# Layer-0 FFN hidden bias: from one 128-row matmul per half to two 64-row matmuls on separate row groups

A Trainium2 kernel in raw Bass, reviewed for correctness before it was run.

## The reference

~~~python
import numpy as np
import jax
import jax.numpy as jnp
def _softmax(x, axis=-1):
    return jax.nn.softmax(x, axis=axis)
def _gelu(x):
    return jax.nn.gelu(x, approximate=True)
def _silu(x):
    return jax.nn.silu(x)
def _sigmoid(x):
    return jax.nn.sigmoid(x)
def _layernorm(x, axis=-1, eps=1e-05):
    m = jnp.mean(x, axis=axis, keepdims=True)
    v = jnp.var(x, axis=axis, keepdims=True)
    return (x - m) / jnp.sqrt(v + eps)
def _scatter_add(tgt, idx, src, axis=0):
    return tgt.at[idx].add(src)
def _segment_sum(src, seg, n):
    return jax.ops.segment_sum(src, seg, n)
kernel_name = 'mk_flamingo_gated_d2_seqx_r4_975273'
def setup_inputs(seed: int=0):
    np.random.seed(seed)
    _w = jnp.asarray
    def _rec_inputs():
        import jax
        import jax.numpy as jnp
        _rk = jax.random.key(seed)
        x = -0.0003929 + 0.9999 * jax.random.normal(jax.random.fold_in(_rk, 1), (2, 1024, 256), jnp.float32)
        _lenS = 1024 - jax.random.randint(jax.random.fold_in(_rk, 7), (2,), 0, max(1, 1024 // 4) + 1, jnp.int32)
        _lenS2 = 77 - jax.random.randint(jax.random.fold_in(_rk, 8), (2,), 0, max(1, 77 // 4) + 1, jnp.int32)
        _ctx_512P = jax.random.normal(jax.random.fold_in(_rk, 11), (2, 16, 128), jnp.float32)
        _ctx_512c = jax.random.dirichlet(jax.random.fold_in(_rk, 511), 0.3 * jnp.ones((16,), jnp.float32), (2, 77))
        _ctx_512t = jnp.einsum('bsk,bkd->bsd', _ctx_512c, _ctx_512P)
        _ctx_512t = _ctx_512t * jax.lax.rsqrt(jnp.mean(jnp.square(_ctx_512t)) + 1e-12) * 0.953939
        ctx_512 = 4.13588e-05 + 0.999923 * (_ctx_512t + 0.3 * jax.random.normal(jax.random.fold_in(_rk, 611), (2, 77, 128), jnp.float32))
        _g = jax.random.normal(jax.random.fold_in(_rk, 9001), (2, 2), jnp.float32)
        _g = jnp.sign(_g) * jnp.maximum(jnp.abs(_g), 1.0) + (_g == 0) * 1.0
        g_xattn = _g[0]
        g_ffn = _g[1]
        return (x, ctx_512, g_xattn, g_ffn)
    x, ctx_512, g_xattn, g_ffn = _rec_inputs()
    def _L0_xattn_setup():
        import jax, jax.numpy as jnp
        import numpy as np
        B, LQ, LK = (8, 512, 512)
        QD, KD, VD = (256, 128, 128)
        key = jax.random.key(seed)
        ks = jax.random.split(key, 9)
        s = 0.02
        return {'query': jax.random.normal(ks[0], (B, LQ, QD), jnp.float32), 'key': jax.random.normal(ks[1], (B, LK, KD), jnp.float32), 'value': jax.random.normal(ks[2], (B, LK, VD), jnp.float32), 'Wq': jax.random.normal(ks[3], (QD, QD), jnp.float32) * s, 'bq': jnp.zeros((QD,), jnp.float32), 'Wk': jax.random.normal(ks[4], (KD, QD), jnp.float32) * s, 'bk': jnp.zeros((QD,), jnp.float32), 'Wv': jax.random.normal(ks[5], (VD, QD), jnp.float32) * s, 'bv': jnp.zeros((QD,), jnp.float32)}
    _L0_xattn_all = _L0_xattn_setup()
    _L0_xattn_in = {k: v for k, v in _L0_xattn_all.items() if k in ('Wq', 'bq', 'Wk', 'bk', 'Wv', 'bv')}
    del _L0_xattn_all
    def _L0_ffn_setup():
        import jax, jax.numpy as jnp
        import numpy as np
        MANT_BITS = 8
        _PWL_X = jnp.linspace(-4.0, 4.0, 33, dtype=jnp.float32)
        _PWL_Y = 0.5 * _PWL_X * (1.0 + jax.lax.erf(_PWL_X / jnp.sqrt(jnp.float32(2.0))))
        def float2fix(x, mantissa_bits):
            s = jnp.float32(2.0 ** mantissa_bits)
            q = jnp.round(x * s) / s
            return x + jax.lax.stop_gradient(q - x)
        def pwlin_gelu_basic(x, mantissa_bits_in, mantissa_bits_out):
            xq = float2fix(x, mantissa_bits_in)
            y = jnp.interp(xq, _PWL_X, _PWL_Y)
            y = jnp.where(xq > 4.0, xq, jnp.where(xq < -4.0, jnp.float32(0.0), y))
            return float2fix(y, mantissa_bits_out)
        key = jax.random.key(seed)
        k_x, k_w1, k_b1, k_w2, k_b2 = jax.random.split(key, 5)
        dim, ff_dim = (256, 1024)
        B, S = (32, 128)
        sc1 = 1.0 / np.sqrt(dim)
        sc2 = 1.0 / np.sqrt(ff_dim)
        return {'x': jax.random.normal(k_x, (B, S, dim), dtype=jnp.float32), 'w1': jax.random.uniform(k_w1, (dim, ff_dim), jnp.float32, -sc1, sc1), 'b1': jax.random.uniform(k_b1, (ff_dim,), jnp.float32, -sc1, sc1), 'w2': jax.random.uniform(k_w2, (ff_dim, dim), jnp.float32, -sc2, sc2), 'b2': jax.random.uniform(k_b2, (dim,), jnp.float32, -sc2, sc2)}
    _L0_ffn_all = _L0_ffn_setup()
    _L0_ffn_in = {k: v for k, v in _L0_ffn_all.items() if k in ('w1', 'b1', 'w2', 'b2')}
    del _L0_ffn_all
    def _L1_xattn_setup():
        import jax, jax.numpy as jnp
        import numpy as np
        HEADS = 16
        D_MODEL = 256
        IMG_MODEL = 128
        D_K = D_MODEL // HEADS
        key = jax.random.key(seed)
        ks = jax.random.split(key, 12)
        B, LQ, LKV = (8, 512, 256)
        s_dm = 1.0 / np.sqrt(D_MODEL)
        s_im = 1.0 / np.sqrt(IMG_MODEL)
        return {'q': jax.random.normal(ks[0], (B, LQ, D_MODEL), jnp.float32), 'k': jax.random.normal(ks[1], (B, LKV, IMG_MODEL), jnp.float32), 'v': jax.random.normal(ks[2], (B, LKV, IMG_MODEL), jnp.float32), 'Wq': jax.random.normal(ks[3], (D_MODEL, D_MODEL), jnp.float32) * s_dm, 'bq': jnp.zeros((D_MODEL,), jnp.float32), 'Wk': jax.random.normal(ks[4], (IMG_MODEL, D_MODEL), jnp.float32) * s_im, 'bk': jnp.zeros((D_MODEL,), jnp.float32), 'Wv': jax.random.normal(ks[5], (IMG_MODEL, D_MODEL), jnp.float32) * s_im, 'bv': jnp.zeros((D_MODEL,), jnp.float32), 'Wo': jax.random.normal(ks[6], (D_MODEL, D_MODEL), jnp.float32) * s_dm, 'bo': jnp.zeros((D_MODEL,), jnp.float32)}
    _L1_xattn_all = _L1_xattn_setup()
    _L1_xattn_in = {k: v for k, v in _L1_xattn_all.items() if k in ('Wq', 'bq', 'Wk', 'bk', 'Wv', 'bv', 'Wo', 'bo')}
    del _L1_xattn_all
    def _L1_ffn_setup():
        import math
        import jax, jax.numpy as jnp
        import numpy as np
        K = 2
        CAP_FACTOR = 1.0
        EPS = 1e-09
        key = jax.random.key(seed)
        ks = jax.random.split(key, 6)
        B, S, D, H, E = (4, 512, 256, 1024, 8)
        x = jax.random.normal(ks[0], (B, S, D), jnp.float32)
        wg = jax.random.normal(ks[1], (D, E), jnp.float32) * 0.02
        w1 = jax.random.normal(ks[2], (E, D, H), jnp.float32) * 0.02
        b1 = jnp.zeros((E, H), jnp.float32)
        w2 = jax.random.normal(ks[3], (E, H, D), jnp.float32) * 0.02
        b2 = jnp.zeros((E, D), jnp.float32)
        return {'x': x, 'wg': wg, 'w1': w1, 'b1': b1, 'w2': w2, 'b2': b2}
    _L1_ffn_all = _L1_ffn_setup()
    _L1_ffn_in = {k: v for k, v in _L1_ffn_all.items() if k in ('wg', 'w1', 'b1', 'w2', 'b2')}
    del _L1_ffn_all
    return {'x': x, 'ctx_512': ctx_512, 'g_xattn': g_xattn, 'g_ffn': g_ffn, 'L0_xattn_Wq': _L0_xattn_in['Wq'], 'L0_xattn_bq': _L0_xattn_in['bq'], 'L0_xattn_Wk': _L0_xattn_in['Wk'], 'L0_xattn_bk': _L0_xattn_in['bk'], 'L0_xattn_Wv': _L0_xattn_in['Wv'], 'L0_xattn_bv': _L0_xattn_in['bv'], 'L0_ffn_w1': _L0_ffn_in['w1'], 'L0_ffn_b1': _L0_ffn_in['b1'], 'L0_ffn_w2': _L0_ffn_in['w2'], 'L0_ffn_b2': _L0_ffn_in['b2'], 'L1_xattn_Wq': _L1_xattn_in['Wq'], 'L1_xattn_bq': _L1_xattn_in['bq'], 'L1_xattn_Wk': _L1_xattn_in['Wk'], 'L1_xattn_bk': _L1_xattn_in['bk'], 'L1_xattn_Wv': _L1_xattn_in['Wv'], 'L1_xattn_bv': _L1_xattn_in['bv'], 'L1_xattn_Wo': _L1_xattn_in['Wo'], 'L1_xattn_bo': _L1_xattn_in['bo'], 'L1_ffn_wg': _L1_ffn_in['wg'], 'L1_ffn_w1': _L1_ffn_in['w1'], 'L1_ffn_b1': _L1_ffn_in['b1'], 'L1_ffn_w2': _L1_ffn_in['w2'], 'L1_ffn_b2': _L1_ffn_in['b2']}
def reference(x, ctx_512, g_xattn, g_ffn, L0_xattn_Wq, L0_xattn_bq, L0_xattn_Wk, L0_xattn_bk, L0_xattn_Wv, L0_xattn_bv, L0_ffn_w1, L0_ffn_b1, L0_ffn_w2, L0_ffn_b2, L1_xattn_Wq, L1_xattn_bq, L1_xattn_Wk, L1_xattn_bk, L1_xattn_Wv, L1_xattn_bv, L1_xattn_Wo, L1_xattn_bo, L1_ffn_wg, L1_ffn_w1, L1_ffn_b1, L1_ffn_w2, L1_ffn_b2):
    import jax
    import jax.numpy as jnp
    def _L0_xattn_ref(query, key, value, Wq, bq, Wk, bk, Wv, bv):
        import jax, jax.numpy as jnp
        import numpy as np
        B, LQ, LK = (8, 512, 512)
        QD, KD, VD = (256, 128, 128)
        q = jnp.einsum('bld,de->ble', query, Wq) + bq
        k = jnp.einsum('bld,de->ble', key, Wk) + bk
        v = jnp.einsum('bld,de->ble', value, Wv) + bv
        scores = jnp.einsum('bqe,bke->bqk', q, k)
        attn = jax.nn.softmax(scores, axis=-1)
        out = jnp.einsum('bqk,bke->bqe', attn, v)
        return out
    def _L0_ffn_ref(x, w1, b1, w2, b2):
        import jax, jax.numpy as jnp
        import numpy as np
        MANT_BITS = 8
        _PWL_X = jnp.linspace(-4.0, 4.0, 33, dtype=jnp.float32)
        _PWL_Y = 0.5 * _PWL_X * (1.0 + jax.lax.erf(_PWL_X / jnp.sqrt(jnp.float32(2.0))))
        def float2fix(x, mantissa_bits):
            s = jnp.float32(2.0 ** mantissa_bits)
            q = jnp.round(x * s) / s
            return x + jax.lax.stop_gradient(q - x)
        def pwlin_gelu_basic(x, mantissa_bits_in, mantissa_bits_out):
            xq = float2fix(x, mantissa_bits_in)
            y = jnp.interp(xq, _PWL_X, _PWL_Y)
            y = jnp.where(xq > 4.0, xq, jnp.where(xq < -4.0, jnp.float32(0.0), y))
            return float2fix(y, mantissa_bits_out)
        h = jnp.einsum('bsd,df->bsf', x, w1) + b1
        h = float2fix(h, MANT_BITS)
        h = pwlin_gelu_basic(h, MANT_BITS, MANT_BITS)
        h = float2fix(h, MANT_BITS)
        out = jnp.einsum('bsf,fd->bsd', h, w2) + b2
        return float2fix(out, MANT_BITS)
    def _L1_xattn_ref(q, k, v, Wq, bq, Wk, bk, Wv, bv, Wo, bo):
        import jax, jax.numpy as jnp
        import numpy as np
        HEADS = 16
        D_MODEL = 256
        IMG_MODEL = 128
        D_K = D_MODEL // HEADS
        B, LQ, _ = q.shape
        LKV = k.shape[1]
        qh = (q @ Wq + bq).reshape(B, LQ, HEADS, D_K).transpose(0, 2, 1, 3)
        kh = (k @ Wk + bk).reshape(B, LKV, HEADS, D_K).transpose(0, 2, 1, 3)
        vh = (v @ Wv + bv).reshape(B, LKV, HEADS, D_K).transpose(0, 2, 1, 3)
        scale = 1.0 / np.sqrt(D_K)
        scores = jnp.einsum('bhqd,bhkd->bhqk', qh, kh) * scale
        attn = jax.nn.softmax(scores, axis=-1)
        out = jnp.einsum('bhqk,bhkd->bhqd', attn, vh)
        concat = out.transpose(0, 2, 1, 3).reshape(B, LQ, D_MODEL)
        return concat @ Wo + bo
    def _L1_ffn_ref(x, wg, w1, b1, w2, b2):
        import math
        import jax, jax.numpy as jnp
        import numpy as np
        K = 2
        CAP_FACTOR = 1.0
        EPS = 1e-09
        B, S, D = x.shape
        E = wg.shape[1]
        xt = x.reshape(-1, D)
        N = xt.shape[0]
        cap = int(math.ceil(CAP_FACTOR * K * N / E))
        logits = xt.astype(jnp.float32) @ wg.astype(jnp.float32)
        scores = jax.nn.softmax(logits, axis=-1)
        gvals, gidx = jax.lax.top_k(scores, K)
        gvals = gvals / jnp.clip(gvals.sum(-1, keepdims=True), EPS)
        offset = jnp.zeros((E,), jnp.int32)
        pos_l, keep_l = ([], [])
        for kk in range(K):
            m = jax.nn.one_hot(gidx[:, kk], E, dtype=jnp.int32)
            loc = jnp.cumsum(m, axis=0) - 1 + offset[None, :]
            offset = offset + m.sum(axis=0)
            pos = jnp.take_along_axis(loc, gidx[:, kk:kk + 1], axis=1)[:, 0]
            keep = pos < cap
            pos_l.append(jnp.where(keep, pos, 0))
            keep_l.append(keep)
        pos = jnp.stack(pos_l, axis=1)
        keep = jnp.stack(keep_l, axis=1)
        gvals = gvals * keep
        e_flat = gidx.reshape(-1)
        p_flat = pos.reshape(-1)
        kmask = keep.reshape(-1).astype(x.dtype)
        x_rep = jnp.repeat(xt, K, axis=0)
        disp = jnp.zeros((E, cap, D), x.dtype).at[e_flat, p_flat].add(x_rep * kmask[:, None])
        h = jax.nn.gelu(jnp.einsum('ecd,edh->ech', disp, w1) + b1[:, None, :], approximate=False)
        y = jnp.einsum('ech,ehd->ecd', h, w2) + b2[:, None, :]
        yk = y[e_flat, p_flat]
        w = gvals.reshape(-1).astype(x.dtype)
        out = (yk * w[:, None]).reshape(N, K, D).sum(axis=1)
        return out.reshape(B, S, D)
    x = x + jnp.tanh(g_xattn[0]) * _L0_xattn_ref(_layernorm(x, axis=-1), ctx_512, ctx_512, L0_xattn_Wq, L0_xattn_bq, L0_xattn_Wk, L0_xattn_bk, L0_xattn_Wv, L0_xattn_bv)
    x = x + jnp.tanh(g_ffn[0]) * _L0_ffn_ref(_layernorm(x, axis=-1), L0_ffn_w1, L0_ffn_b1, L0_ffn_w2, L0_ffn_b2)
    x = x + jnp.tanh(g_xattn[1]) * _L1_xattn_ref(_layernorm(x, axis=-1), ctx_512, ctx_512, L1_xattn_Wq, L1_xattn_bq, L1_xattn_Wk, L1_xattn_bk, L1_xattn_Wv, L1_xattn_bv, L1_xattn_Wo, L1_xattn_bo)
    x = x + jnp.tanh(g_ffn[1]) * _L1_ffn_ref(_layernorm(x, axis=-1), L1_ffn_wg, L1_ffn_w1, L1_ffn_b1, L1_ffn_w2, L1_ffn_b2)
    return x
_drawn_inputs = setup_inputs
def setup_inputs(seed=0):
    import zlib
    import numpy as np
    out = dict(_drawn_inputs(seed))
    spreads = {'g_ffn': (-1.0, 0.6),
     'L0_xattn_bq': (0.0, 0.369),
     'L0_xattn_bk': (0.0, 0.8),
     'L0_xattn_bv': (0.0, 0.1),
     'L1_xattn_bq': (0.0, 0.325),
     'L1_xattn_bk': (0.0, 0.8),
     'L1_xattn_bv': (0.0, 0.1),
     'L1_xattn_bo': (0.0, 0.1),
     'L1_ffn_b1': (0.0, 0.477),
     'L1_ffn_b2': (0.0, 0.1)}
    factors = {'L0_ffn_b1': 5.125, 'L0_ffn_b2': 4.05}
    for name, (base, spread) in spreads.items():
        noise = np.random.default_rng([zlib.crc32(name.encode()), seed]).standard_normal(out[name].shape)
        drawn = base * np.exp(spread * noise) if base else spread * noise
        out[name] = jnp.asarray(drawn.astype(out[name].dtype))
    for name, factor in factors.items():
        out[name] = (out[name] * factor).astype(out[name].dtype)
    return out
~~~

## The kernel before

This version passed the check below.

Parts that the change does not touch are left out, as marked.

~~~python
from contextlib import ExitStack
import concourse.bass as bass
from concourse import mybir
F32 = mybir.dt.float32
F32R = mybir.dt.float32r
BF16 = mybir.dt.bfloat16
I32 = mybir.dt.int32
U32 = mybir.dt.uint32
ALU = mybir.AluOpType
ACT = mybir.ActivationFunctionType
AX_X = mybir.AxisListType.X
P = 128
GRID8 = 1.5 * 2.0 ** 15
GRID0 = 1.5 * 2.0 ** 23
STEP = 0.25
STEP_UNITS = 64
LN_EPS = 1e-5
GATE_EPS = 1e-9
ORDER = [0, 1, 2, 3, 5, 6, 7, 8, 4, 9]
ROUNDS = ([(0, c) for c in range(4)] + [(1, c) for c in range(4)]
          + [(2, 0), (2, 1), (2, 2), (3, 0), (2, 3), (3, 1), (3, 2), (3, 3), (3, 4)])
PIECES = [(0, 4), (4, 4), (8, 4), (12, 2), (14, 2)]
APPLY_AT, COLUMNS_AT, TOP_AT = {7: 0, 11: 1, 15: 2}, {1: 0, 4: 1, 8: 2, 12: 3}, {7: 0, 11: 1, 13: 2, 16: 3}
HIGH_AT = [1, 3, 5, 7, 9, 11, 13, 14]
LAG, LAG_B = 3, 4
def bcast(ap, shape):
    return ap.to_broadcast(shape)
def flamingo_gated_two_layers(nc, x, ctx_512, g_xattn, g_ffn,
                              Wq0, bq0, Wk0, bk0, Wv0, bv0, w1_0, b1_0, w2_0, b2_0,
                              Wq1, bq1, Wk1, bk1, Wv1, bv1, Wo1, bo1, wg, w1, b1, w2, b2, out):
    B, S, D = x.shape
    KEYS, CD = ctx_512.shape[1:]
    FF = w1_0.shape[1]
    NE = wg.shape[1]
    TOK = B * S
    NT = TOK // P
    NC = NT // 4
    KD = D // P
    PAIRS = FF // (2 * P)
    HEADS, HD = 16, D // 16
    HH = HEADS // KD
    HK = HH * KEYS
    KP = KEYS + 1
    KJ = -(-HK // P)
    CAP = 2 * TOK // NE
    SLOT_TILES = NE * CAP // P
    NB_PAIRS = NC * PAIRS
    RING = 2 * PAIRS
    BLOCKS = [(0, 0, 2), (0, 2, 2)] + [(e, 0, 4) for e in range(1, NE - 1)] + [(NE - 1, 0, 2), (NE - 1, 2, 2)]
    INPUTS = [(0, 0, 2), (0, 2, 2)] + [(e, 0, 4) for e in range(1, NE)]
    NG = len(BLOCKS) * PAIRS
    NS = 8
# ... lines 53 to 56 left out
    normed_rows = nc.dram_tensor("normed_rows", [TOK, D], F32).ap()
    normed_tiles = normed_rows.rearrange("(t p) d -> p t d", p=P)
    with ExitStack() as ctx:
        def sb(name, shape, dt=F32):
            return ctx.enter_context(nc.sbuf_tensor(name, shape, dt))
        def sem(name):
            return ctx.enter_context(nc.semaphore(name))
# ... lines 64 to 83 left out
        NBR = 4 + 8 + 8 * NE + 8
# ... lines 85 to 106 left out
        PS = ctx.enter_context(nc.psum_tensor("PS", [P, 8, 512], F32))
# ... lines 108 to 148 left out
        KW = take(1, KD, 2, KEYS)
# ... lines 150 to 218 left out
        T = PS[:, 0:2, :]
        H = PS[:, 2:6, :].rearrange("p (s f) n -> p s f n", s=2)
        O = PS[:, 6:8, :].rearrange("p b (t d) -> p (b t) d", d=D)
        SA_pad = [PS[:, 2 + 2 * i, 0:4 * KP].rearrange("p (t n) -> p t n", t=4) for i in range(2)]
        SA = [s[:, :, 0:KEYS] for s in SA_pad]
        ATA = [PS[:, 3 + 2 * i, :] for i in range(2)]
        SC = PS[:, 2:5, :]
# ... lines 226 to 228 left out
        LG = PS[:, 1, 0:4 * NE].rearrange("p (t e) -> p t e", t=4)
# ... lines 230 to 343 left out
        NR = len(ROUNDS)
# ... lines 345 to 351 left out
        def x_ready(eng, stage, c):
# ... lines 353 to 356 left out
            elif stage == 2:
                eng.wait_ge(x2_ready, c + 1)
            else:
                eng.wait_ge(x3_ready, PIECES[c][0] + PIECES[c][1])
        def round_used(eng, r):
            s, c = ROUNDS[r] if r < NR else (4, 0)
            if s == 0:
                eng.wait_ge(a_scores, c + 1)
            elif s == 1:
                eng.wait_ge(hid_ready, PAIRS * (c + 1))
            elif s == 2:
                eng.wait_ge(q_ready, c + 1)
                eng.wait_ge(lgT_ready, c + 1)
            elif s == 3:
                eng.wait_ge(lgT_ready, NC)
            else:
                eng.wait_ge(hid_ready, NB_PAIRS + PAIRS * (r - NR + 1))
        def turns_to(r):
            return sum(1 for q in range(r + 1) if q >= NR or ROUNDS[q][0] != 3)
        def step_of(G):
            n, p = divmod(G, PAIRS)
            e, first, count = BLOCKS[n]
            r = NR + (n if e == 0 else e + 1)
            return e, p, first, count, r
        INPUT_AT = [None, 1] + [PAIRS * (e + 1) - 2 for e in range(1, NE)]
        def sums_in_front(n):
            banks = {b for b in (0, 1) if BLOCKS[n][1] <= 2 * b < BLOCKS[n][1] + BLOCKS[n][2]}
            return max([m + 1 for m in range(n)
                        if banks & {b for b in (0, 1) if BLOCKS[m][1] <= 2 * b < BLOCKS[m][1] + BLOCKS[m][2]}], default=0)
        block = ctx.enter_context(nc.Block())
        N_CTX, N_V0, N_LATER = 2, 4, 9
        PLACES = [(j, h) for j in range(KJ) for h in range(HH) if KEYS * h < min(P * (j + 1), HK) and KEYS * (h + 1) > P * j]
        @block.sync
        def _(sp):
            def later(dst, src):
                sp.dma_start(dst, src).then_inc(setup_loaded, 16)
            def load_x(c):
                sp.dma_start(xr[:, 4 * c:4 * c + 4, :], xf[:, 4 * c:4 * c + 4, :]).then_inc(x_loaded[c], 16)
            def for_v0(dst, src):
                sp.dma_start(dst, src).then_inc(v0_loaded, 16)
            def rows(src):
                return src.rearrange("(r p) -> r p", p=P)
            load_x(0)
            sp.dma_start(wq0_sb, Wq0.rearrange("(k p) e -> p k e", p=P)).then_inc(wq0_loaded, 16)
            load_x(1)
            sp.dma_start(wv1_sb, Wv1).then_inc(v1_loaded, 16)
            for_v0(wv0_sb, Wv0)
            for_v0(bv0_row[0:1, :], bv0.rearrange("(r p) -> r p", r=1))
            for_v0(gates[:, 0:2], g_xattn.partition_broadcast(P))
            for_v0(gates[:, 2:4], g_ffn.partition_broadcast(P))
            load_x(2)
            later(wk1_sb, Wk1)
            later(bias_rows[B1_0 - 4:B1_0 + 4, :], rows(b1_0))
            later(bias_rows[B1 - 4:B1 - 4 + 8 * NE, :], b1.rearrange("e (r p) -> (e r) p", p=P))
            for at_row, src in ((BQ1, bq1), (BK1, bk1), (BV1, bv1), (BO1, bo1)):
                later(bias_rows[at_row - 4:at_row - 2, :], rows(src))
            for row in (0, 32):
                later(b1_rows[row:row + 8, :], rows(b1_0))
            load_x(3)
            def load_unit(u):
                p = u % PAIRS
                a, b = (w1_0, w2_0) if u < PAIRS else (w1[u // PAIRS - 1], w2[u // PAIRS - 1])
                if u >= 2:
                    sp.wait_ge(w_hi_ready, u - 1)
                    sp.wait_ge(w_lo_ready, u - 1)
                dst = w_raw[:, u % 2, :, :, :]
                sp.dma_start(dst[:, 0, :, :],
                             a.rearrange("(k p) f -> p k f", p=P)[:, :, 256 * p:256 * p + 256]
                             ).then_inc(raw_loaded[u % 2], 16)
                sp.dma_start(dst[:, 1, :, :],
                             b[256 * p:256 * p + 256, :].rearrange("(f p) d -> p f d", p=P)
                             ).then_inc(raw_loaded[u % 2], 16)
            def save(d):
                r = round_of(3, d)
                i, n = tiles_of(r)
                sp.wait_ge(x3_ready, i + n)
                sp.dma_start(out_tiles[:, i:i + n, :], xr[:, i:i + n, :]).then_inc(out_init, 16)
                sp.wait_ge(xn_ready, r + 1)
                sp.dma_start(normed_tiles[:, i:i + n, :], xn[:, r % 2, 0:n, :]).then_inc(xn_saved[r % 2], 16)
            load_unit(0)
            load_unit(1)
            for dst, src in ((wq1_raw, Wq1), (wg_raw[:, :, :], wg)):
                sp.dma_start(dst, src.rearrange("(k p) e -> p k e", p=P)).then_inc(query_loaded, 16)
            for dst, src in ((wo[:, :, 0:D], Wo1.rearrange("(k p) e -> p k e", p=P)),
# ... lines 441 to 471 left out
        def _(pool):
# ... lines 473 to 487 left out
            link(pool.affine_select(out=rowmask, in_=rowmask, compare_op=ALU.is_ge, fill=0.0,
                                    base=0, pattern=[[P, KJ], [-KEYS, HH]], channel_multiplier=1))
            pool.affine_select(out=rowmask, in_=rowmask, compare_op=ALU.is_ge, fill=0.0,
                               base=KEYS - 1, pattern=[[-P, KJ], [KEYS, HH]],
                               channel_multiplier=-1).then_inc(consts_made, 1)
            pool.memset(ones_bf[:, :], 1.0).then_inc(consts_made, 1)
            link(pool.memset(tri[:, :], 0.0))
            pool.affine_select(out=tri[:, :], in_=tri[:, :], compare_op=ALU.is_ge, fill=-1.0,
                               base=-1, pattern=[[1, P]], channel_multiplier=-1).then_inc(consts_made, 1)
            link(pool.memset(tri_up[:, :], 0.0))
            pool.affine_select(out=tri_up[:, :], in_=tri_up[:, :], compare_op=ALU.is_ge, fill=1.0,
                               base=-1, pattern=[[1, P]], channel_multiplier=-1).then_inc(consts_made, 1)
            pool.wait_ge(consts_made, 7)
            def power(r):
                pool.wait_ge(var_ready, r + 1)
                n = tiles_of(r)[1]
                pool.tensor_tensor(rstd[:, r % NS, 0:n], ve[:, r % NS, 0:n], minus_half[:, 0:n],
                                   ALU.pow).then_inc(rstd_ready, 1)
            def low_parts(u, a=0, b=2):
                if a == 0:
                    pool.wait_ge(w_hi_ready, u + 1)
                ins = pool.tensor_tensor(w_lo[:, u % RING, a:b, :, :].rearrange("p a b c -> p (a b c)"),
                                         w_raw[:, u % 2, a:b, :, :].rearrange("p a b c -> p (a b c)"),
                                         w_hi[:, u % RING, a:b, :, :].rearrange("p a b c -> p (a b c)").bitcast(F32),
                                         ALU.subtract)
                if b == 2:
                    ins.then_inc(w_lo_ready, 1)
            pool.tensor_tensor(pick_row, bcast(ident[:, 0:8].unsqueeze(2), [P, 8, P]),
                               bcast(ident[:, 32:40].unsqueeze(2), [P, 8, P]), ALU.add).then_inc(pick_ready, 1)
            power(0)
            power(1)
            pool.wait_ge(xn_ready, 2)
            pool.memset(Vblk[:, :, :, 0:P], 0.0).then_inc(vblk_zeroed, 1)
            power(2)
            for c in range(1, NC):
                pool.wait_ge(a_scores, c + 1)
                low_parts(c - 1, 0, 1)
                power(c + 2)
                low_parts(c - 1, 1, 2)
            pool.wait_ge(knot_ready, 1)
            low_parts(NC - 1)
            power(NC + 2)
            power(NC + 3)
            power(2 * NC)
            pool.wait_ge(hT_used, NB_PAIRS)
            flag = dict(allow_small_or_imprecise_dtypes=True)
            pool.iota(iota_e, pattern=[[1, NE]], base=0, channel_multiplier=0, **flag).then_inc(rt_consts, 1)
            pool.iota(tile_of, pattern=[[0, 2], [1, NT]], base=0, channel_multiplier=0, **flag).then_inc(rt_consts, 1)
            pool.iota(places, pattern=[[1, P], [0, 2]], base=0, channel_multiplier=0, **flag).then_inc(rt_consts, 1)
            pool.iota(part1, pattern=[[1, 1]], base=1, channel_multiplier=1, **flag).then_inc(rt_consts, 1)
            link(pool.memset(notfirst, 1.0))
            pool.memset(notfirst[:, :, 0:1], 0.0).then_inc(rt_consts, 1)
            def low_beside(i, t):
                pool.wait_ge(c_max, t + 1)
                low_parts(PAIRS + i)
            power(round_of(2, 1))
# ... lines 544 to 558 left out
            def gather(i):
# ... lines 560 to 565 left out
                for j in range(count):
                    a = 4 * e + first + j
                    pool.indirect_dma_start(xn[:, (NR + i) % 2, j, :], None, normed_rows,
                                            bass.IndirectOffsetOnAxis(ap=src_idx[:, a:a + 1].bitcast(U32), axis=0),
                                            bounds_check=TOK - 1, oob_is_err=False).then_inc(gathered[i % 2][j], 16)
            def scatter(e):
                if e == 0:
# ... lines 573 to 575 left out
                for j in range(4):
                    a = 4 * e + j
                    pool.wait_ge(y_ready, a + 1)
                    pool.indirect_dma_start(out_rows,
                                            bass.IndirectOffsetOnAxis(ap=dst_idx[:, a:a + 1].bitcast(U32), axis=0),
                                            yD[:, e % 2, j, :], None, bounds_check=TOK - 1, oob_is_err=False,
                                            compute_op=ALU.add).then_inc(added, 16)
            for i in range(3):
                gather(i)
# ... lines 585 to 590 left out
        def _(act):
# ... lines 592 to 609 left out
            def high_parts(u):
# ... lines 611 to 613 left out
                if u >= RING:
                    v = u - RING
                    act.wait_ge(hT_used, NB_PAIRS if v < PAIRS else NB_PAIRS + v + 1)
                act.activation(w_hi[:, u % RING, :, :, :].rearrange("p a b c -> p (a b c)"),
                               w_raw[:, u % 2, :, :, :].rearrange("p a b c -> p (a b c)"),
# ... lines 619 to 638 left out
            act.activation(KW, PS[:, 6, 0:KD * 2 * KEYS].rearrange("p (m b k) -> p m b k", m=KD, b=2),
                           ACT.Copy).then_inc(kw_copied, 1)
            act.wait_ge(v0_loaded, 16 * N_V0)
            act.activation(tg[:, :], gates[:, :], ACT.Tanh).then_inc(tanh_ready, 1)
            act.wait_ge(v1_psum, 1)
# ... lines 644 to 684 left out
            def apply(r):
                act.wait_ge(shift_ready, 1 if r < 2 * NC else 2)
                act.wait_ge(tr_ready, turns_to(r - 2))
                c = ROUNDS[r][1]
# ... lines 689 to 704 left out
            def to_grid(g):
# ... lines 706 to 708 left out
                act.activation(aB[:, g % 2, :, :], H[:, g % 2, :, :], ACT.Identity,
                               bias=small[:, 18:19]).then_inc(grid_ready, 1)
            def ffn_output(c):
                act.wait_ge(hT_used, PAIRS * (c + 1))
                act.wait_ge(tr_ready, NC + c + 2)
                act.activation(xn[:, (c + 1) % 2, :, :].bitcast(I32), O, ACT.Copy, scale=256.0).then_inc(o_free, 1)
            def copy_queries(c):
                act.wait_ge(q_ready, c + 1)
                for m in range(KD):
                    act.activation(qT[:, m, :], T[:, m, :], ACT.Identity,
                                   bias=biasT[:, BQ1 + m:BQ1 + m + 1]).then_inc(q_copied, 1)
            act.activation(minus_ident, ident[:, :], ACT.Copy, scale=-1.0).then_inc(minus_ready, 1)
            to_grid(0)
            for g in range(NB_PAIRS + 1):
                r = NC + g // PAIRS + 1
                if g < NB_PAIRS:
# ... lines 725 to 729 left out
                    act.activation(g0B[:, g % 2, :, :], kB[:, g % 2, :, :], ACT.Gelu,
                                   bias=small[:, 16:17]).then_inc(gelu_ready, 1)
                    act.activation(kB[:, g % 2, :, :], kB[:, g % 2, :, :], ACT.Gelu,
                                   bias=small[:, 17:18]).then_inc(gelu_ready, 1)
                    if g + 1 < NB_PAIRS:
                        to_grid(g + 1)
# ... lines 736 to 829 left out
        def _(dve):
# ... lines 831 to 845 left out
            def variances(r, ins):
# ... lines 847 to 853 left out
                dve.tensor_scalar(ve[:, r % NS, 0:n], mv[:, r % NS, 0:n, 1], LN_EPS, None,
                                  ALU.add).then_inc(var_ready, 1)
            def stats(r):
                for i in range(tiles_of(r)[1]):
                    ins = row_stats(r, i)
                variances(r, ins)
            def apply(r):
# ... lines 861 to 866 left out
                for i in range(n):
                    ins = dve.tensor_scalar(xn[:, r % 2, i, :], xr[:, first + i, :],
                                            mv[:, r % NS, i, 0:1], rstd[:, r % NS, i:i + 1],
                                            ALU.subtract, ALU.mult)
                ins.then_inc(xn_ready, 1)
            def x_lo(r):
                dve.wait_ge(xhi_ready, turns_to(r) - NC)
                n = P * tiles_of(r)[1]
                dve.tensor_tensor(xT_lo[:, r % 2, :, 0:n], T[:, :, 0:n], xT_hi[:, r % 2, :, 0:n].bitcast(F32),
                                  ALU.subtract).then_inc(xlo_ready, 1)
            link(dve.memset(small[:, 16:17], -GRID8))
            link(dve.memset(small[:, 17:18], STEP - GRID8))
            link(dve.memset(small[:, 18:19], GRID8))
            link(dve.memset(bias_hl.bitcast(F32), 0.0))
            dve.wait_ge(consts_made, 7)
            stats(0)
            apply(0)
            dve.tensor_reduce(par, headmask.rearrange("p (s h) -> p h s", h=2), AX_X, ALU.add).then_inc(par_ready, 1)
            dve.tensor_copy(Vblk[:, :, :, P:P + HH], bcast(rowmask.unsqueeze(2), [P, KJ, 4, HH]))
            dve.memset(bq_pad.bitcast(F32), 0.0)
            link(dve.memset(ones_hl.bitcast(F32), 0.0))
            dve.tensor_copy(ones_hl[0:1, :], ones_row[0:1, :])
            dve.tensor_copy(ones_hl[32:33, :], ones_row[32:33, :]).then_inc(ones_ready, 1)
            stats(1)
            dve.wait_ge(kw_copied, 1)
            dve.tensor_tensor(bq_hl[32:33], PS[32:33, 5, 0:2 * KEYS].rearrange("p (b k) -> p b k", b=2),
                              bq_hl[32:33].bitcast(F32),
                              ALU.subtract).then_inc(bq_ready, 1)
            apply(1)
            stats(2)
            def split_first_bias():
                dve.wait_ge(setup_loaded, 16 * N_LATER)
                dve.tensor_copy(bias_hl[0:8, :], b1_rows[0:8, :])
                link(dve.tensor_copy(bias_hi[32:40, :], b1_rows[32:40, :]))
                dve.tensor_tensor(bias_hl[32:40, :], b1_rows[32:40, :], bias_hi[32:40, :].bitcast(F32),
                                  ALU.subtract).then_inc(bias_split, 1)
            def split_queries():
                dve.wait_ge(query_loaded, 32)
                link(dve.tensor_copy(wq_hi[:, :, :], wq1_raw))
                dve.tensor_tensor(wq_lo[:, :, :], wq1_raw, wq_hi[:, :, :].bitcast(F32),
                                  ALU.subtract).then_inc(late_split, 1)
            def centre_gate():
                dve.wait_ge(bo_ready, 1)
                dve.scalar_tensor_tensor(out=wg_raw[:, :, :],
                                         in0=bcast(bo_bc[:, D:D + NE].unsqueeze(1), [P, KD, NE]), scalar=-1.0 / D,
                                         in1=wg_raw[:, :, :], op0=ALU.mult, op1=ALU.add).then_inc(wg_ready, 1)
                dve.tensor_scalar(bo_unit[:, :], biasT[:, BO1:BO1 + KD], tg[:, 1:2], None, ALU.mult).then_inc(wg_ready, 1)
            def split_gate():
                dve.wait_ge(wg_ready, 2)
                link(dve.tensor_copy(wg_hi[:, :, :], wg_raw[:, :, :]))
                dve.tensor_tensor(wg_lo[:, :, :], wg_raw[:, :, :], wg_hi[:, :, :].bitcast(F32),
                                  ALU.subtract).then_inc(wg_ready, 1)
            def output_units():
                dve.wait_ge(late_loaded, 48)
                dve.memset(ones_b2.bitcast(F32), 0.0)
                link(dve.tensor_copy(b2_hl, b2_raw))
                for row in (0, 32):
                    dve.tensor_copy(ones_b2[row:row + 1, :], ones_bf[row:row + 1, :])
                dve.tensor_tensor(b2_hl[32:33, :], b2_raw[32:33], b2_hl[32:33, :].bitcast(F32),
                                  ALU.subtract).then_inc(late_split, 1)
                dve.tensor_scalar(tg_unit, tg[:, 2:3], 2.0 ** -8, None, ALU.mult).then_inc(late_split, 1)
            def shifts(r, n):
                dve.wait_ge(rstd_ready, r + n)
                here = slice(r % 4, r % 4 + n)
                at = slice(r % NS, r % NS + n)
                dve.scalar_tensor_tensor(out=shift_by[:, here, :], in0=mv[:, at, :, 0], scalar=-1.0,
                                         in1=rstd[:, at, :], op0=ALU.mult, op1=ALU.mult).then_inc(shift_ready, 1)
            recip_at = []
            def attended(c):
                dve.wait_ge(a_pv, c + 1)
                dve.wait_ge(dve_chain, recip_at[c])
                for i in range(4):
                    t = 4 * c + i
                    dve.scalar_tensor_tensor(out=xr[:, t, :], in0=O[:, i, :], scalar=soft[:, c % 2, 2, i:i + 1],
                                             in1=xr[:, t, :], op0=ALU.mult, op1=ALU.add).then_inc(x1_ready, 1)
            for c in range(NC):
                dve.wait_ge(a_scores, c + 1)
                if c >= 2:
                    dve.wait_ge(a_exp, 4 * (c - 1))
                dve.tensor_reduce(soft[:, c % 2, 0, :], SA[c % 2], AX_X, ALU.max, negate=True).then_inc(a_max, 1)
                if c >= 1:
                    stats(c + 2)
# ... lines 949 to 974 left out
            def interpolate(g):
                k = kB[:, g % 2, :, :]
                dve.wait_ge(gelu_ready, 2 * (g + 1))
                dve.tensor_tensor(k, k, g0B[:, g % 2, :, :], ALU.subtract).then_inc(rise_ready, 1)
                dve.wait_ge(dve_chain, offset_at[g % 2])
                dve.wait_ge(rise_ready, g + 1)
                dve.scalar_tensor_tensor(out=k, in0=k, scalar=256.0 / STEP_UNITS, in1=aB[:, g % 2, :, :].bitcast(I32),
                                         op0=ALU.mult, op1=ALU.mult).then_inc(weighted, 1)
            def quantise(g):
# ... lines 984 to 986 left out
                dve.scalar_tensor_tensor(out=hB[:, g % 2, :, :].bitcast(I32), in0=g0B[:, g % 2, :, :], scalar=256.0,
                                         in1=kB[:, g % 2, :, :], op0=ALU.mult, op1=ALU.add).then_inc(quant_ready, 1)
            def low_half(g):
                dve.wait_ge(hhi_ready, g + 1)
                if g >= 4:
                    dve.wait_ge(hT_used, g - 3)
                dve.scalar_tensor_tensor(out=hT_lo[:, g % 4, :, :], in0=hB[:, g % 2, :, :].bitcast(I32),
                                         scalar=2.0 ** -8, in1=hT_hi[:, g % 4, :, :].bitcast(F32),
                                         op0=ALU.mult, op1=ALU.subtract).then_inc(hlo_ready, 1)
            def ffn_residual(c):
                dve.wait_ge(o_free, c + 1)
                dve.scalar_tensor_tensor(out=xr[:, 4 * c:4 * c + 4, :], in0=xn[:, (c + 1) % 2, :, :].bitcast(I32),
                                         scalar=tg_unit,
                                         in1=xr[:, 4 * c:4 * c + 4, :], op0=ALU.mult,
                                         op1=ALU.add).then_inc(x2_ready, 1)
            def shift(t):
                dve.wait_ge(c_scores, 3 * t + 2)
# ... lines 1004 to 1008 left out
                mx = nmaxC[:, t % 2, :]
                dve.tensor_reduce(mx[:, 12:16], rest, AX_X, ALU.max, negate=True).then_inc(c_max, 1)
                dve.wait_ge(c_scores, 3 * t + 3)
                link(dve.tensor_reduce(mx[:, 0:12].rearrange("p (b h) -> p b h", b=2), big, AX_X, ALU.max,
                                       negate=True))
                dve.tensor_tensor(eC[:, t % 2, 0:12, :].rearrange("p (b h) k -> p b h k", b=2), big,
                                  bcast(mx[:, 0:12].rearrange("p (b h) -> p b h", b=2).unsqueeze(3),
                                        [P, 2, 6, KEYS]), ALU.add).then_inc(c_shift, 1)
                dve.tensor_tensor(eC[:, t % 2, 12:16, :], rest, bcast(mx[:, 12:16].unsqueeze(2), [P, 4, KEYS]),
                                  ALU.add).then_inc(c_shift, 1)
            for g in range(NB_PAIRS + LAG):
                r = NC + g // PAIRS + 1
# ... lines 1021 to 1046 left out
            def normalise(s):
# ... lines 1048 to 1053 left out
                dve.tensor_tensor(conc[:, s % 2, :].rearrange("p (m h d) -> p m h d", m=2, h=HH),
                                  pv[:, :, 0:P].rearrange("p m (h d) -> p m h d", h=HH),
                                  bcast(rc.unsqueeze(3), [P, 2, HH, HD]), ALU.mult).then_inc(c_conc, 1)
            def heads_out(s):
                dve.wait_ge(c_wo, s + 1)
                dve.tensor_tensor(yC[:, s % 2, :], AT1[:, 0:D + NE], bo_bc[:, :], ALU.add).then_inc(c_wofree, 1)
                dve.wait_ge(c_wofree, s + 1)
            def heads_residual(s):
                dve.scalar_tensor_tensor(out=xr[:, s, :], in0=yC[:, s % 2, 0:D], scalar=tg[:, 1:2], in1=xr[:, s, :],
                                         op0=ALU.mult, op1=ALU.add).then_inc(x3_ready, 1)
            def heads_logits(s):
                dve.wait_ge(lg_copied, s // 4 + 1)
                dve.tensor_tensor(logits[:, s, :], yC[:, s % 2, D:D + NE], logits[:, s, :], ALU.add).then_inc(lg_added, 1)
            def rows_logits(c):
                r = round_of(2, c)
# ... lines 1069 to 1152 left out
            link(ins)
            dve.tensor_scalar(ve[:, r4 % NS, 0:n], mv[:, r4 % NS, 0:n, 1], LN_EPS, None, ALU.add).then_inc(var_ready, 1)
            dve.wait_ge(dve_chain, posk_at)
            mark(dve.tensor_scalar(expert_base, posk, float(CAP), 2.0 * SLOT_TILES, ALU.is_ge, ALU.mult))
# ... lines 1157 to 1167 left out
            def rows_hot(part):
                here = slice(4 * part, 4 * part + 4)
                dve.tensor_tensor(onehotB[:, here, :, :], paired(bl[:, 8 * part:8 * part + 8], P),
                                  bcast(places.unsqueeze(1), [P, 4, P, 2]), ALU.is_equal).then_inc(rt_hot, 1)
            dve.tensor_tensor(onehotA, paired(al_b, 32), bcast(places[:, 0:32, :].unsqueeze(1), [P, 16, 32, 2]),
                              ALU.is_equal).then_inc(rt_tile, 1)
# ... lines 1174 to 1186 left out
            link(dve.scalar_tensor_tensor(out=posk, in0=PS[:, 4, 32:64], scalar=float(P), in1=posk,
                                          op0=ALU.mult, op1=ALU.add))
            dve.tensor_scalar(src_idx[:, :], posk, 1.0, -1.0, ALU.max, ALU.add).then_inc(idx_ready, 1)
            link(dve.tensor_scalar(scr_idx, posk, 0.0, 2.0 * TOK, ALU.is_equal, ALU.mult))
            dve.wait_ge(idx_ready, 1)
            dve.tensor_tensor(dst_idx[:, :], src_idx[:, :], scr_idx, ALU.add).then_inc(idx_ready, 1)
            dve.wait_ge(rt_exp, 1)
            link(dve.tensor_reduce(sume, elog, AX_X, ALU.add))
# ... lines 1195 to 1216 left out
            def split_hidden(G):
# ... lines 1218 to 1223 left out
                dve.tensor_tensor(hT_lo[:, k % 4, :, 0:n], gD[:, G % 2, :, 0:n],
                                  hT_hi[:, k % 4, :, 0:n].bitcast(F32), ALU.subtract).then_inc(hlo_ready, 1)
            def low_parts(u):
                dve.wait_ge(w_hi_ready, u + 1)
                dve.tensor_tensor(w_lo[:, u % RING, :, :, :].rearrange("p a b c -> p (a b c)"),
                                  w_raw[:, u % 2, :, :, :].rearrange("p a b c -> p (a b c)"),
                                  w_hi[:, u % RING, :, :, :].rearrange("p a b c -> p (a b c)").bitcast(F32),
                                  ALU.subtract).then_inc(w_lo_ready, 1)
            def expert_out(e, tiles, signal, count):
                dve.wait_ge(signal, count)
# ... lines 1234 to 1237 left out
                dve.tensor_tensor(tD[:, tiles, :], o, bcast(b2e_bc[:, e, :].unsqueeze(1), [P, t, D]),
                                  ALU.add).then_inc(sum_ready, 1)
                dve.wait_ge(sum_ready, w + 1)
                for j in range(tiles.start, tiles.stop):
# ... lines 1242 to 1257 left out
            for G in range(NG + LAG):
                if G < NG:
# ... lines 1260 to 1264 left out
                    if G == 6:
                        dve.wait_ge(rt_slots, 2)
                        link(dve.tensor_copy(slot_gate[:, :], slot_sums[:, 64:96]))
                        link(dve.tensor_tensor(slot_gate[:, :], slot_gate[:, :], slot_sums[:, 32:64], ALU.add))
                        dve.tensor_tensor(slot_gate[:, :], slot_gate[:, :], slot_sums[:, 0:32], ALU.add).then_inc(gates_read, 1)
                    u = 2 * PAIRS + G - LAG - 1
                    if 3 * PAIRS <= u < (NE + 1) * PAIRS:
# ... lines 1272 to 1275 left out
        def _(pe):
            def split_mm(o, lhs, rhs, start, stop, skip=False):
                (lh, ll), (rh, rl) = lhs, rhs
                pe.matmul(o, lh, rh, start=start, stop=False, skip_group_check=skip)
# ... lines 1280 to 1317 left out
            keep_warm(4, 6)
            pe.wait_ge(ctx_loaded, 16 * N_CTX)
            for b in range(2):
                ins = pe.transpose(PS[:, 2, KEYS * b:KEYS * (b + 1)], ctx_sb[0:KEYS, b, :], ident[0:KEYS, 0:KEYS])
# ... lines 1322 to 1416 left out
            transpose_x(1)
            pe.wait_ge(v0_loaded, 16 * N_V0)
            pe.matmul(PS[0:KEYS, 6, :].rearrange("p (b d) -> p b d", b=2), ones_row[0:1, 0:KEYS],
                      bcast(bv0_row[0:1, :].unsqueeze(1), [1, 2, D]), start=True, stop=False, skip_group_check=True)
            for b in range(2):
                ins = pe.matmul(PS[0:KEYS, 6, D * b:D * b + D], ctxT[:, b, :], wv0_sb, start=False, stop=(b == 1),
                                skip_group_check=True)
            ins.then_inc(setup_psum, 1)
            keep_warm(4, 4)
            attend_turn(0)
            pe.wait_ge(setup_loaded, 16 * N_LATER)
            keys(5, wk1_sb)
            pe.transpose(PS[:, 5, 320:320 + NBR - 4], bias_rows[0:NBR - 4, :], ident[0:NBR - 4, 0:NBR - 4]
                         ).then_inc(setup_psum, 1)
            for c in range(1, NC):
                attend_scores(c)
                transpose_x(c + 1)
                attend_values(c - 1)
                attend_turn(c)
            def unit_of(g):
                if g < NB_PAIRS:
                    return g % PAIRS
                e, p = step_of(g - NB_PAIRS)[0:2]
                return (e + 1) * PAIRS + p
            def hidden(g):
                if g < NB_PAIRS:
                    r, first, n = NC + g // PAIRS, 0, 4
                else:
                    _, _, first, n, r = step_of(g - NB_PAIRS)
                    first -= INPUTS[r - NR][1]
                u = unit_of(g)
                pe.wait_ge(xlo_ready, turns_to(r))
                pe.wait_ge(w_lo_ready, u + 1)
                if 2 <= g < NB_PAIRS:
                    pe.wait_ge(grid_ready, g - 1)
                elif g >= NB_PAIRS + 2:
                    pe.wait_ge(e_gelu, 2 * (g - NB_PAIRS - 1))
                if g == 0:
                    pe.wait_ge(bias_split, 1)
                    pe.wait_ge(pick_ready, 1)
                for f in range(2):
                    if g < NB_PAIRS:
                        pe.matmul(H[:, g % 2, f, :].rearrange("p (a b) -> p a b", a=4),
                                  bias_hl, bcast(pick_row[:, 2 * (g % PAIRS) + f, :].unsqueeze(1), [P, 4, P]),
                                  start=True, stop=False)
                    for k in range(KD):
                        w = [a[:, u % RING, 0, k, P * f:P * f + P] for a in (w_hi, w_lo)]
                        ins = split_mm(H[:, g % 2, f, 0:P * n], w, xT(r, k, P * first, P * n), k == 0 and g >= NB_PAIRS,
                                       k == KD - 1)
                ins.then_inc(hid_ready, 1)
            def project(g, only=None):
                u = unit_of(g)
                n, p = divmod(g, PAIRS)
                pe.wait_ge(hlo_ready, g + 1)
                if p == 0 and 0 < n <= NC:
                    pe.wait_ge(o_free, n)
                elif p == 0 and n > NC:
                    pe.wait_ge(sum_ready, sums_in_front(n - NC))
                if p == 0 and g < NB_PAIRS:
                    pe.wait_ge(late_split, 2)
                    for half in range(2):
                        pe.matmul(O[:, 2 * half:2 * half + 2, :], ones_b2, bcast(b2_hl.unsqueeze(1), [33, 2, D]),
                                  start=True, stop=False, skip_group_check=True)
                tile, count = step_of(g - NB_PAIRS)[2:4] if g >= NB_PAIRS else (0, 4)
                alone = g >= NB_PAIRS + NG - PAIRS
                for i in range(tile, tile + count) if only is None else [only]:
                    for f in range(2):
                        a = P * (i - tile)
                        h = [t[:, g % 4, f, a:a + P] for t in (hT_hi, hT_lo)]
                        w = [a[:, u % RING, 1, f, :] for a in (w_hi, w_lo)]
                        first = p == 0 and f == 0 and (i % 2 == 0 or alone) and g >= NB_PAIRS
                        last = p == PAIRS - 1 and f == 1 and (i % 2 == 1 or alone)
                        ins = split_mm(O_last[:, 0, :] if alone and i == 3 else O[:, i, :], h, w, first, last, skip=True)
                    if i == 2 and g == NB_PAIRS + NG - 1:
                        ins.then_inc(half_done, 1)
# ... lines 1492 to 1664 left out
            pe.matmul(PS[:, 5, 0:256].rearrange("p (e s) -> p e s", e=NE)[:, :, 1:2 * NT], tri_up[:, :], shifted,
                      start=False, stop=True).then_inc(rt_rank, 1)
            keep_warm(3, 0)
            pe.wait_ge(rt_sel, 2)
# ... lines 1669 to 1699 left out
_INS = ["x", "ctx_512", "g_xattn", "g_ffn",
# ... lines 1701 to 1705 left out
def kernel(**inputs):
# ... lines 1707 to 1711 left out
    for name in _INS:
        a = np.ascontiguousarray(inputs[name])
        arrays[f"in_{name}"] = a
        args.append(nc.dram_tensor(f"in_{name}", a.shape, mybir.dt.from_np(a.dtype), kind="ExternalInput").ap())
    out = nc.dram_tensor("out", inputs["x"].shape, F32, kind="ExternalOutput").ap()
# ... lines 1717 to 1720 left out
~~~

## The change

The layer-0 FFN bias enters the hidden PSUM banks through a selector matmul over a high and a low part of `b1`. The change keeps a second copy of both parts at partitions 64 and 96 and extends `pick_row` to match. The bias for half f=0 then uses rows 0 to 63 and the bias for half f=1 uses rows 64 to 127. The two 64-row matmuls are issued back to back into different banks, so the array can overlap them and the bias costs about half the time.

~~~diff
--- before.py
+++ after.py
@@ -383,9 +383,9 @@
             banks = {b for b in (0, 1) if BLOCKS[n][1] <= 2 * b < BLOCKS[n][1] + BLOCKS[n][2]}
             return max([m + 1 for m in range(n)
                         if banks & {b for b in (0, 1) if BLOCKS[m][1] <= 2 * b < BLOCKS[m][1] + BLOCKS[m][2]}], default=0)
         block = ctx.enter_context(nc.Block())
-        N_CTX, N_V0, N_LATER = 2, 4, 9
+        N_CTX, N_V0, N_LATER = 2, 4, 11
         PLACES = [(j, h) for j in range(KJ) for h in range(HH) if KEYS * h < min(P * (j + 1), HK) and KEYS * (h + 1) > P * j]
         @block.sync
         def _(sp):
             def later(dst, src):
@@ -409,9 +409,9 @@
             later(bias_rows[B1_0 - 4:B1_0 + 4, :], rows(b1_0))
             later(bias_rows[B1 - 4:B1 - 4 + 8 * NE, :], b1.rearrange("e (r p) -> (e r) p", p=P))
             for at_row, src in ((BQ1, bq1), (BK1, bk1), (BV1, bv1), (BO1, bo1)):
                 later(bias_rows[at_row - 4:at_row - 2, :], rows(src))
-            for row in (0, 32):
+            for row in (0, 32, 64, 96):
                 later(b1_rows[row:row + 8, :], rows(b1_0))
             load_x(3)
             def load_unit(u):
                 p = u % PAIRS
@@ -511,10 +511,12 @@
                                          w_hi[:, u % RING, a:b, :, :].rearrange("p a b c -> p (a b c)").bitcast(F32),
                                          ALU.subtract)
                 if b == 2:
                     ins.then_inc(w_lo_ready, 1)
-            pool.tensor_tensor(pick_row, bcast(ident[:, 0:8].unsqueeze(2), [P, 8, P]),
-                               bcast(ident[:, 32:40].unsqueeze(2), [P, 8, P]), ALU.add).then_inc(pick_ready, 1)
+            pool.tensor_tensor(small[:, 0:8], ident[:, 0:8], ident[:, 32:40], ALU.add)
+            link(pool.tensor_tensor(small[:, 8:16], ident[:, 64:72], ident[:, 96:104], ALU.add))
+            pool.tensor_tensor(pick_row, bcast(small[:, 0:8].unsqueeze(2), [P, 8, P]),
+                               bcast(small[:, 8:16].unsqueeze(2), [P, 8, P]), ALU.add).then_inc(pick_ready, 1)
             power(0)
             power(1)
             pool.wait_ge(xn_ready, 2)
             pool.memset(Vblk[:, :, :, 0:P], 0.0).then_inc(vblk_zeroed, 1)
@@ -895,12 +897,15 @@
             apply(1)
             stats(2)
             def split_first_bias():
                 dve.wait_ge(setup_loaded, 16 * N_LATER)
-                dve.tensor_copy(bias_hl[0:8, :], b1_rows[0:8, :])
-                link(dve.tensor_copy(bias_hi[32:40, :], b1_rows[32:40, :]))
-                dve.tensor_tensor(bias_hl[32:40, :], b1_rows[32:40, :], bias_hi[32:40, :].bitcast(F32),
-                                  ALU.subtract).then_inc(bias_split, 1)
+                for row in (0, 64):
+                    dve.tensor_copy(bias_hl[row:row + 8, :], b1_rows[row:row + 8, :])
+                    ins = dve.tensor_copy(bias_hi[row + 32:row + 40, :], b1_rows[row + 32:row + 40, :])
+                link(ins)
+                for row in (32, 96):
+                    dve.tensor_tensor(bias_hl[row:row + 8, :], b1_rows[row:row + 8, :],
+                                      bias_hi[row:row + 8, :].bitcast(F32), ALU.subtract).then_inc(bias_split, 1)
             def split_queries():
                 dve.wait_ge(query_loaded, 32)
                 link(dve.tensor_copy(wq_hi[:, :, :], wq1_raw))
                 dve.tensor_tensor(wq_lo[:, :, :], wq1_raw, wq_hi[:, :, :].bitcast(F32),
@@ -1451,15 +1456,16 @@
                     pe.wait_ge(grid_ready, g - 1)
                 elif g >= NB_PAIRS + 2:
                     pe.wait_ge(e_gelu, 2 * (g - NB_PAIRS - 1))
                 if g == 0:
-                    pe.wait_ge(bias_split, 1)
+                    pe.wait_ge(bias_split, 2)
                     pe.wait_ge(pick_ready, 1)
+                for f in range(2 if g < NB_PAIRS else 0):
+                    half = slice(64 * f, 64 * f + 64)
+                    pe.matmul(H[:, g % 2, f, :].rearrange("p (a b) -> p a b", a=4),
+                              bias_hl[half, :], bcast(pick_row[half, 2 * (g % PAIRS) + f, :].unsqueeze(1), [64, 4, P]),
+                              start=True, stop=False)
                 for f in range(2):
-                    if g < NB_PAIRS:
-                        pe.matmul(H[:, g % 2, f, :].rearrange("p (a b) -> p a b", a=4),
-                                  bias_hl, bcast(pick_row[:, 2 * (g % PAIRS) + f, :].unsqueeze(1), [P, 4, P]),
-                                  start=True, stop=False)
                     for k in range(KD):
                         w = [a[:, u % RING, 0, k, P * f:P * f + P] for a in (w_hi, w_lo)]
                         ins = split_mm(H[:, g % 2, f, 0:P * n], w, xT(r, k, P * first, P * n), k == 0 and g >= NB_PAIRS,
                                        k == KD - 1)
~~~

## The check

The check is the build for the chip, then a run in the instruction-level simulator with its race detector on. The run must end, and the outputs must be finite and agree with the reference within bounds. The ways it can end:

A. it passes
B. a data race: two accesses to the same memory (SBUF, PSUM or DRAM) that nothing orders, a PSUM bank conflict among them
C. a semaphore race: a wait that different increments can meet, or an increment or clear that is not ordered with a wait and can change what the wait sees
D. deadlock or hang: instructions wait on each other for ever, whether the build finds the cycle, the simulator stops, or the run times out
E. NaN or inf turns up in an output or on the way
F. wrong values: finite, but they differ from the reference by more than the check allows
G. a read of memory that was never written or still holds another tile's data, or an access out of bounds
H. the build refuses the kernel: no space, an operand or instruction that the hardware rules do not allow, or a check of the builder such as low-precision accumulation
I. the chip stops the program with an error

## The review, before the run

**DMA counts.** `later` is called once for `wk1_sb`, twice for `bias_rows`, four times in the `at_row` loop and now four times for `b1_rows`. That makes 11, which matches `N_LATER = 11`. Both visible waits use `16 * N_LATER`, that is 176, the full total, so a partial mix of increments cannot satisfy them. The new transfers wait on nothing, so they add no cycle.

**Vector split.** The four copies write `bias_hl` rows 0 and 64 and `bias_hi` rows 32 and 96. `link(ins)` sits on the last copy and so covers the earlier ones. The old code relied on the same in-order completion: in `output_units` the unlinked memset of `ones_b2` is followed by a linked copy and then a rewrite of `ones_b2`. The subtractions read `b1_rows` and `bias_hi` at the same start partition (32 or 96), so no instruction mixes quadrants. There is still one `link` here, so recorded `dve_chain` positions do not move.

**`bias_split`.** It now gets two increments from one call, and the PE waits for 2. The early linked memset of `bias_hl` zeroes the rows between the groups, so no operand row is unwritten.

**Pool selector.** The first add to `small[:, 0:8]` has no link and the second has one; the third instruction reads both outputs. The Trainium skill's GPSIMD page says that consecutive Pool instructions do not order the cores, so a completion wait is needed. The link gives it: the second add completes only when all cores finish it, and each core runs in order. The passing `low_parts(c - 1, 0, 1)` also carries no increment and depends on a later Pool increment. The extra Pool link should only advance a running count.

**Selector values.** `pick_row[p, j, :]` is 1 for p in {j, 32+j, 64+j, 96+j}. In rows 0 to 63 with j = 2(g%4) this adds high and low of chunk j once. In rows 64 to 127 with j = 2(g%4)+1 it again adds each part once. The bias is not doubled, because each matmul sees only 64 rows.

**PSUM.** `H[:, s, f, :]` is bank 2+2s+f, so the two row groups write different banks, as the Trainium skill's PSUM page requires of concurrent row tiles. The f=1 bank is now opened earlier than before. No wait stood between the halves, and `grid_ready >= g-1` covers ACT's read of both halves from pair g-2. Each bank gets one `start=True`. The following `split_mm` starts only for `g >= NB_PAIRS`, so the bias is accumulated onto and not cleared. For expert steps the bias loop runs zero times and `k == 0` still starts the group.

**Matmul shapes.** The lhs is [64, 128] and the rhs [64, 4, 128], giving 512 fp32 in one bank. Start partitions 0 and 64 are legal row tile positions on the TensorE page of the Trainium skill. Both operands are sliced identically.

**Numerics.** The terms are the same hi+lo pair in the same order as before.

**Least trust.** Three declarations are not shown. `small[:, 0:16]` must be free at this point. Its visible uses are columns 16, 17 and 18; a live view in 0:16, such as the exponent constant used by `power`, would be overwritten. A late Vector user would be ordered by `rstd_ready`, which Pool raises afterwards. `b1_rows` and `bias_hi` must also reach partition 104. `bias_hl` was already a 128-row operand, but those two were previously seen only up to row 40. Neither declaration changes in the diff, so safety depends on both already being wide enough. Nothing visible contradicts that.

Chances: A 0.81, B 0.05, C 0.02, D 0.01, E 0.01, F 0.03, G 0.02, H 0.05, I 0.00.

Forecast: A

## The result

The version passed the check. It also gave the right result on a Trainium2 chip.

## Which parts matter

Each of these was run through the same check:

- the change without its part at lines 515 to 516 (from `pool.tensor_tensor(pick_row, bcast(ident[:, 0:8].unsqueeze(2), [P, 8, `) of the kernel before: gave wrong values ("output 0 (2, 1024, 256): relative error 3.911e-02 (under 2e-2 is asked for); farthest at (0, 702, 231): -2.5640716552734375 for -1.945914387702942")
- the change without its part at lines 899 to 902 (from `dve.tensor_copy(bias_hl[0:8, :], b1_rows[0:8, :])`) of the kernel before: deadlocked ("DeadlockException: Deadlock detected! / simulate(): machine quiescent with 11 timeline(s) still parked — deadlock: /   core 0 I-110: parked on SemWait { wait: SyncWait { sync_type: semaphore, id: 139, ant_name: Some("w_lo_ready"), wait_mode: sem_ge_imm, wait_value: Some(4), wait_reg: None }, receive_overhead_ns: 0 }")
- the change without its part at lines 1455 to 1461 (from `pe.wait_ge(bias_split, 1)`) of the kernel before: gave wrong values ("output 0 (2, 1024, 256): relative error 5.592e-02 (under 2e-2 is asked for); farthest at (1, 739, 38): 0.5014258623123169 for -0.114299476146698")

## Why

The version passes because four things agree: which rows hold the bias, which rows `pick_row` selects, which rows each matmul reads, and how many increments the PE waits for. Three runs with one part left out show that selector, split and matmul must change together.

**Selector.** `pick_row` now has a one in column group j at rows j, 32+j, 64+j and 96+j. The matmul takes `half = slice(64 * f, 64 * f + 64)`, so each half meets exactly one high row and one low row of its chunk.

- With the old Pool line kept, rows 64 to 127 of `pick_row` are zero, so every f=1 half loses its bias. That run gave "relative error 3.911e-02".
- With the old PE lines kept, the single 128-row matmul meets all four ones and adds the bias twice in both halves. That run gave "relative error 5.592e-02".
- The second error is about 1.43 times the first. Twice as many channels off by one bias would give roughly that (the square root of two), so the sizes fit this reading but do not prove it.

**Split and its count.** The loop `for row in (32, 96):` raises `bias_split` twice, and `hidden` waits with `pe.wait_ge(bias_split, 2)`. With the old split kept, the count stops at 1 and the run deadlocks.

In code order, the PE reaches this wait in `hidden(0)`, before any later pair. The printed timeline is parked on `w_lo_ready` at 4. Among the lines shown, that value is waited for in `load_unit(5)` on SP (`u - 1`) and in `hidden(g)` on the PE for g = 3, 7, 11 and 15 (`u + 1`). The PE cannot get past `hidden(0)`, so the printed one is most likely SP. Pool raises the fourth `w_lo_ready` in `low_parts(NC - 1)`, behind `pool.wait_ge(knot_ready, 1)`. The producer of `knot_ready` is not printed, so the middle of that chain is inference. SP would then be a downstream waiter, with the PE's wait for the missing `bias_split` increment at the root.

**PSUM.** `H[:, g % 2, f, :]` gives each half its own bank, so the two `start=True` matmuls now issued back to back clear different banks. The following `split_mm` has start true only when `k == 0 and g >= NB_PAIRS`, so it adds to the bias. The waits at the head of `hidden` stand before both halves, as before. From g=2 up to `NB_PAIRS - 1`, `grid_ready` at `g - 1` says that ACT has read both halves of pair g-2. Two halves in one bank would let the second start clear the first half's written bits (not run).

**Loads.** There are 1 + 2 + 4 + 4 = 11 calls of `later`, and `N_LATER` is 11. Leaving 9 would let the wait pass before every transfer had landed. Eleven with only two `b1_rows` copies would never be met (neither was run).

**Pool scratch.** The two adds into `small` are followed by one `link`, on the second, and then by the read. The race detector accepted this. Dropping the link was not run.

**Not settled.** The declarations of `small`, `b1_rows` and `bias_hi` are not printed. The pass shows that columns 0 to 15 of `small` could be overwritten and that the other two reach row 103, but not by what margin. With the old PE lines the wait also fell back to 1; that run was reported for wrong values. No timing is shown, so the expected gain is unproven.

## On a chip

A simulator pass does not by itself show that two 64-row matmuls overlapping on different row groups are harmless on silicon; by the PSUM rule cited in the review, hardware does not keep different row tiles out of one bank, and the code meets this by giving f=0 and f=1 separate banks. This version did give the right result on a Trainium2 chip; whether the two matmuls overlapped there is not shown.

## The review in hindsight

The forecast was right. The deciding step was the selector count: "The bias is not doubled, because each matmul sees only 64 rows." The run with the old PE lines fits exactly that doubling, and the run with the old Pool line fits the missing ones in rows 64 to 127. The review also matched the two `bias_split` increments to the wait for 2, and the run with the old split deadlocked.

One step was looser than it reads. The review said of the Pool adds that "a completion wait is needed", from a rule about partitions that a different core wrote. These adds are elementwise over the same partitions, so each core reads back only what it wrote itself, and that rule does not demand the link here. Whether the link is needed on other grounds, such as a write that has not yet landed when the next instruction reads, was not tried; the link is there.

The unseen declarations named as least trusted (`small`, `b1_rows` and `bias_hi`) turned out to be sufficient.

## What to carry to other kernels

When one contraction is split into row groups, check for each group that the data rows, the selector rows and the matmul slice name the same partitions, and count how often each term is selected: old and new parts mixed here lost the bias in half the channels or, by the row count, added it twice. Recount every semaphore whose producer became a loop; a wait raised to 2 with a producer that still signals once stopped the whole kernel. Put the outputs of matmuls issued back to back on different row groups, with no wait or explicit drain between them, in different PSUM banks.
